# A change to a kernel

A Trainium2 kernel in raw Bass. Each change is traced through the code before it is run; then its result is given, and at the end why.

## The inputs

From the reference program:

~~~python
kernel_name = 'mk_flamingo_gated_d1_seqx_r4_95759a'
_drawn_inputs = setup_inputs
def setup_inputs(seed: int=0):
    np.random.seed(seed)
    _w = jnp.asarray
    def _rec_inputs():
        import jax
        import jax.numpy as jnp
        _rk = jax.random.key(seed)
        x = 7.22e-05 + 1 * jax.random.normal(jax.random.fold_in(_rk, 1), (16, 128, 512), jnp.float32)
        _lenS = 128 - jax.random.randint(jax.random.fold_in(_rk, 7), (16,), 0, max(1, 128 // 4) + 1, jnp.int32)
        _lenS2 = 128 - jax.random.randint(jax.random.fold_in(_rk, 8), (16,), 0, max(1, 128 // 4) + 1, jnp.int32)
        _ctx_2048P = jax.random.normal(jax.random.fold_in(_rk, 11), (16, 16, 512), jnp.float32)
        _ctx_2048c = jax.random.dirichlet(jax.random.fold_in(_rk, 511), 0.3 * jnp.ones((16,), jnp.float32), (16, 128))
        _ctx_2048t = jnp.einsum('bsk,bkd->bsd', _ctx_2048c, _ctx_2048P)
        _ctx_2048t = _ctx_2048t * jax.lax.rsqrt(jnp.mean(jnp.square(_ctx_2048t)) + 1e-12) * 0.953939
        ctx_2048 = 4.13588e-05 + 0.999923 * (_ctx_2048t + 0.3 * jax.random.normal(jax.random.fold_in(_rk, 611), (16, 128, 512), jnp.float32))
        _g = jax.random.normal(jax.random.fold_in(_rk, 9001), (2, 1), jnp.float32)
        _g = jnp.sign(_g) * jnp.maximum(jnp.abs(_g), 1.0) + (_g == 0) * 1.0
        g_xattn = _g[0]
        g_ffn = _g[1]
        return (x, ctx_2048, g_xattn, g_ffn)
    x, ctx_2048, g_xattn, g_ffn = _rec_inputs()
    def _L0_xattn_setup():
        import jax, jax.numpy as jnp
        import numpy as np
        N_HEAD = 8
        key = jax.random.key(seed)
        k1, k2, k3 = jax.random.split(key, 3)
        b, d, m = (4, 256, 512)
        c, n = (256, 512)
        q = jax.random.normal(k1, (b, d, m), dtype=jnp.float32)
        k = jax.random.normal(k2, (d // d * b, d, n), dtype=jnp.float32).reshape(b, d, n)
        v = jax.random.normal(k3, (b, c, n), dtype=jnp.float32)
        return {'q': q, 'k': k, 'v': v}
    _L0_xattn_all = _L0_xattn_setup()
    _L0_xattn_in = {k: v for k, v in _L0_xattn_all.items() if k in ()}
    del _L0_xattn_all
    def _L0_ffn_setup():
        import jax, jax.numpy as jnp
        import numpy as np
        B, S, H, E = (4, 512, 512, 8)
        key = jax.random.key(seed)
        k_x, k_wg, k_w, k_b = jax.random.split(key, 4)
        x = jax.random.normal(k_x, (B, S, H), dtype=jnp.float32)
        wg = jax.random.normal(k_wg, (H, E), dtype=jnp.float32) * (1.0 / np.sqrt(H))
        W = jax.random.normal(k_w, (E, H, H), dtype=jnp.float32) * (1.0 / np.sqrt(H))
        b = jax.random.normal(k_b, (E, H), dtype=jnp.float32) * 0.01
        return {'x': x, 'wg': wg, 'W': W, 'b': b}
    _L0_ffn_all = _L0_ffn_setup()
    _L0_ffn_in = {k: v for k, v in _L0_ffn_all.items() if k in ('wg', 'W', 'b')}
    del _L0_ffn_all
    return {'x': x, 'ctx_2048': ctx_2048, 'g_xattn': g_xattn, 'g_ffn': g_ffn, 'L0_ffn_wg': _L0_ffn_in['wg'], 'L0_ffn_W': _L0_ffn_in['W'], 'L0_ffn_b': _L0_ffn_in['b']}
def setup_inputs(seed=0):
    import zlib
    import numpy as np
    out = dict(_drawn_inputs(seed))
    spreads = {}
    factors = {'L0_ffn_b': 8.0}
    for name, (base, spread) in spreads.items():
        noise = np.random.default_rng([zlib.crc32(name.encode()), seed]).standard_normal(out[name].shape)
        drawn = base * np.exp(spread * noise) if base else spread * noise
        out[name] = jnp.asarray(drawn.astype(out[name].dtype))
    for name, factor in factors.items():
        out[name] = (out[name] * factor).astype(out[name].dtype)
    return out
~~~

## The kernel

This version passes the check below. Parts that the changes do not touch are left out, as marked.

~~~python
import concourse.bass as bass
from concourse import mybir
from contextlib import ExitStack
F32, BF16, I32, U32 = mybir.dt.float32, mybir.dt.bfloat16, mybir.dt.int32, mybir.dt.uint32
ALU = mybir.AluOpType
ACT = mybir.ActivationFunctionType
AX = mybir.AxisListType
NB, ROWS, DM = 16, 128, 512
NH, DH = 8, 16
NG, NJ = 2, 4
NC = DM // 128
STEPS = NG * NC
# ... lines 13 to 15 left out
KA = 128
EPS = 1e-5
NE = 8
NT = NB * ROWS
CAP = NT
NSLOT = NT // 128 + NE - 1
NONE = 2 * NT
# ... lines 23 to 34 stand in the diff
    def __init__(self, eng, sem):
        self.eng, self.sem, self.base, self.n = eng, sem, 0, 0
    def add(self, op):
        op.then_inc(self.sem, 1)
        self.n += 1
    def settle(self):
        self.eng.wait_ge(self.sem, self.base + self.n)
def wait(eng, sem, value):
    if not isinstance(value, int) or value > 0:
        eng.wait_ge(sem, value)
# ... lines 45 to 64 stand in the diff
        def sb(name, shape, dt=F32):
            return ctx.enter_context(nc.sbuf_tensor(name, shape, dt))
        def sem(name):
            return ctx.enter_context(nc.semaphore(name))
        parts_dram = nc.dram_tensor("parts_dram", [NB, 2, NP, ROWS, DM], BF16, kind="Internal").ap()
        recs_dram = nc.dram_tensor("recs_dram", [NT, REC], F32, kind="Internal").ap()
        table_dram = nc.dram_tensor("table_dram", [NE * CAP, 1], I32, kind="Internal").ap()
        table_blocks = table_dram.rearrange("(k p) o -> k (p o)", p=128)
        identity = sb("identity", [128, 128])
        earlier = sb("earlier", [128, 128], BF16)
# ... lines 75 to 77 left out
        gates = sb("gates", [128, 4])
# ... lines 79 to 82 left out
        expert_iota = sb("expert_iota", [128, NE])
        block_iota = sb("block_iota", [128, NE, NB])
# ... lines 85 to 91 stand in the diff
        xp_in = sb("xp_in", [128, DM])
        k_in = sb("k_in", [128, DM])
        v_in = sb("v_in", [128, NC, NG, NJ, DH])
        x_in = sb("x_in", [128, DM])
# ... lines 96 to 98 left out
        q_stack = sb("q_stack", [128, 2, NG, NJ, DM], BF16)
# ... lines 100 to 105 stand in the diff
        low_num = sb("low_num", [128, DM])
        high_num = sb("high_num", [128, DM])
        num = sb("num", [128, DM])
        den = sb("den", [128, DM])
# ... lines 110 to 116 stand in the diff
        rs1 = sb("rs1", [128, 3])
        st2 = sb("st2", [128, 6])
        mv2 = sb("mv2", [128, 2])
        rs2 = sb("rs2", [128, 3])
        logits = sb("logits", [128, NE])
# ... lines 122 to 127 left out
        gate_inv = sb("gate_inv", [128, 1])
        onehot = sb("onehot", [128, NE], BF16)
        place = sb("place", [128, NE])
# ... lines 131 to 134 left out
        count = sb("count", [128, NE])
# ... lines 136 to 149 left out
        slot_f = sb("slot_f", [128, 4])
        slot_block = sb("slot_block", [128, 1], I32)
        slot_expert = sb("slot_expert", [1, 128], I32)
        slot_tokens = sb("slot_tokens", [32, 128], I32)
        slot_tokens_f = sb("slot_tokens_f", [32, 128])
        token_cols = sb("token_cols", [128, 32], I32)
        ps_scores = ctx.enter_context(nc.psum_tensor("ps_scores", [128, 2, 2, DM], F32))
        ps_ring = ctx.enter_context(nc.psum_tensor("ps_ring", [128, 2, DM], F32))
        ps_pv = ctx.enter_context(nc.psum_tensor("ps_pv", [128, NG, DM], F32))
# ... lines 159 to 165 left out
        w_loaded = sem("w_loaded")
# ... lines 167 to 173 stand in the diff
        gates_ready = sem("gates_ready")
        ln1_stats, ln1_rstd, qn_ready = sem("ln1_stats"), sem("ln1_rstd"), sem("qn_ready")
        high_cast, mid_cast = sem("high_cast"), sem("mid_cast")
# ... lines 177 to 188 stand in the diff
        onehot_ready, dest_ready, gate_ready = sem("onehot_ready"), sem("dest_ready"), sem("gate_ready")
        dve_chain, pool_chain = sem("dve_chain"), sem("pool_chain")
        bias_in = sem("bias_in")
        slots_ready, expert_ready = sem("slots_ready"), sem("expert_ready")
        tokens_in, tokens_f, cols_ready = sem("tokens_in"), sem("tokens_f"), sem("cols_ready")
# ... lines 194 to 196 left out
        y_stored = [sem(f"y_stored{r}") for r in range(NREC)]
# ... lines 198 to 207 stand in the diff
            start = after_first() if after_first else None
# ... lines 209 to 221 left out
        def _(sp):
# ... lines 223 to 255 left out
            def load_shift(B, g):
                sp.wait_ge(shift_ready, B.b * 2 + (g + 1))
                for t in range(NP):
                    sp.dma_start(q_stack[KS + t:KS + t + 1, B.p, g].rearrange("o j (c m) -> o (j c) m", c=NC),
                                 shift_parts[:, g, t]).then_inc(shift_in[g], 16)
            def load_weights(B):
                n = NC * NE * DM // NB
                sp.dma_start(w_sb[:].rearrange("p c e n -> p (c e n)")[:, bass.ds(B.b * n, n)],
                             w_t[bass.ds(B.b, 1)].rearrange("o p n -> (o p) n")).then_inc(w_loaded, 16)
# ... lines 265 to 271 stand in the diff
            sp.dma_start(wg_sb[:].rearrange("p c e -> p (c e)"), wg_t).then_inc(consts_in, 16)
            load_values(Batch(0, 0))
            load_rows_keys(Batch(0, 1))
            sp.wait_ge(dve_const, DVE_CONSTS)
            for g in range(NG):
                load_stack(Batch(0, 0), g)
# ... lines 278 to 293 stand in the diff
                    load_stack(B.plus(2), 0)
                if not isinstance(B.b, int) or B.b + 4 < NB:
                    load_rows_keys(B.plus(4))
                if nxt:
                    load_shift(B.plus(1), 0)
# ... lines 299 to 306 stand in the diff
            sp.dma_start(bias_sb.rearrange("p e n -> p (e n)"), bias.partition_broadcast(128)).then_inc(bias_in, 16)
            store_record(Batch(7, 1))
        @block.gpsimd
        def _(pool):
            chain = Chain(pool, pool_chain)
            steps = [lambda: nc.gpsimd.memset(identity[:], 0.0),
                     lambda: nc.gpsimd.affine_select(out=identity[:], in_=identity[:], compare_op=ALU.not_equal, fill=1.0,
                                                     base=0, pattern=[[-1, 128]], channel_multiplier=1),
                     lambda: nc.gpsimd.memset(earlier[:], 1.0),
                     lambda: nc.gpsimd.affine_select(out=earlier[:], in_=earlier[:], compare_op=ALU.is_gt, fill=0.0,
                                                     base=0, pattern=[[1, 128]], channel_multiplier=-1),
# ... lines 318 to 362 left out
            def lows(B):
                for s in range(2):
                    pool.wait_ge(mid_cast, B.b * 2 + (s + 1))
                    nc.gpsimd.tensor_tensor(parts[:, s, 2], resid[:, s], parts[:, s, 1], ALU.subtract).then_inc(low_ready, 1)
# ... lines 367 to 369 left out
            def add_attention(B):
                pool.wait_ge(high_read, B.b + 1)
                chain.add(nc.gpsimd.tensor_tensor(num[:], low_num[:], high_num[:], ALU.add))
# ... lines 373 to 385 stand in the diff
                                        ALU.subtract).then_inc(shift_ready, 1)
            def store_tokens(B):
                pool.wait_ge(dest_ready, B.b + 1)
                stand_alone(pool)
                if isinstance(B.b, int) and B.b == 0:
                    pool.wait_ge(table_set, 16)
                pool.indirect_dma_start(table_dram, bass.IndirectOffsetOnAxis(ap=dest_i[:, 0:1], axis=0),
                                        token_i[:], None).then_inc(table_out, 16)
            for n in range(3):
# ... lines 395 to 398 left out
                if n == 0:
# ... lines 400 to 425 stand in the diff
            add_attention(last)
            rstd2(last)
            store_tokens(last)
            pool.wait_ge(slots_ready, 1)
            pool.wait_ge(table_out, 16 * NB)
# ... lines 431 to 437 stand in the diff
                                        bass.IndirectOffsetOnAxis(ap=token_cols[:, s:s + 1], axis=0),
# ... lines 439 to 453 left out
        def _(act):
            act.wait_ge(consts_in, 16 * 3)
            nc.scalar.activation(gates[:, 2:4], gates[:, 0:2], ACT.Tanh).then_inc(gates_ready, 1)
            def norm1(B):
                act.wait_ge(ln1_rstd, B.b + 1)
                wait(act, rest_ready, B.b * 2)
# ... lines 460 to 470 stand in the diff
                    wait(act, parts_out, B.b * 16)
                    nc.scalar.copy(parts[:, s, 0], src[:]).then_inc(high_cast, 1)
            def cast_mid(B):
                for s in range(2):
                    act.wait_ge(rest_ready, B.b * 2 + (s + 1))
                    nc.scalar.copy(parts[:, s, 1], resid[:, s]).then_inc(mid_cast, 1)
# ... lines 477 to 483 left out
            def sum_gate(B):
                act.wait_ge(top_ready, B.b + 1)
                nc.scalar.activation(gate_exp[:], logits[:], ACT.Exp, bias=neg_top[:],
                                     accum_out=gate_sum[:]).then_inc(gate_summed, 1)
# ... lines 488 to 499 left out
            def emit(B, prev, prev2, nxt, prep):
                for k in range(STEPS):
                    exps(B, k)
                    if k == 1 and prev:
# ... lines 504 to 526 stand in the diff
                wait(act, y_full, s - 1)
                nc.scalar.copy(xt[:, r % 2].rearrange("p c n -> p (c n)"), ps_xt[:, r % 2]).then_inc(f_xt_ready, 1)
# ... lines 529 to 533 left out
        def _(dve):
            chain = Chain(dve, dve_chain)
            steps = [lambda: nc.vector.memset(v_ones[:].rearrange("p a c g j d -> p (a c g j d)"), 1.0),
# ... lines 537 to 539 left out
                     lambda: nc.vector.memset(zeros[:], 0.0),
# ... lines 541 to 547 stand in the diff
                      lambda: nc.vector.tensor_scalar(low_gate[:], low_half[:], gates[:, 2:3], None, ALU.mult),
                      lambda: nc.vector.tensor_scalar(high_gate[:], high_half[:], gates[:, 2:3], None, ALU.mult),
# ... lines 550 to 556 left out
            for e in range(NE):
# ... lines 558 to 577 stand in the diff
            def mean1(B):
                chain.settle()
                stand_alone(dve)
                nc.vector.bn_aggr(mv1[:], st1[:]).then_inc(ln1_stats, 1)
            def turn_sums(B, g):
                if g == 0:
                    dve.wait_ge(low_read, B.b + 1)
                else:
                    dve.wait_ge(pv_done, B.b * STEPS + STEPS)
                nc.vector.transpose(den_turned[:, g], ps_pv[:, g]).then_inc((low_turned, high_turned)[g], 1)
            def invert_sums(B, g):
                dve.wait_ge((low_turned, high_turned)[g], B.b + 1)
                at = DH if g == 0 else 0
                chain.add(nc.vector.reciprocal(recip[:, g], den_turned[:, g].rearrange("p (t c) -> p t c", c=32)[:, :, at]))
            def spread_sums(g):
                chain.settle()
                to = 0 if g == 0 else DH
                chain.add(nc.vector.tensor_copy(recip_turned[:].rearrange("p (t c) -> p t c", c=32)[:, :, to:to + DH],
                                                recip[:, g].unsqueeze(2).to_broadcast([128, DM // 32, DH])))
            def turn_back(B):
                chain.settle()
                wait(dve, x1_done, B.b)
# ... lines 600 to 615 stand in the diff
                chain.settle()
                nc.vector.tensor_scalar(neg_top[:], top[:, 0:1], -1.0, None, ALU.mult).then_inc(top_ready, 1)
                chain.add(nc.vector.max_index(top_at[:], top[:], logits[:]))
            def expert_number(B):
                chain.settle()
                chain.add(nc.vector.tensor_copy(top_f[:], top_at[:, 0:1]))
# ... lines 622 to 632 stand in the diff
                chain.add(nc.vector.tensor_tensor(place[:], place[:], onehot[:], ALU.mult))
            def sum_places(B):
                chain.settle()
                chain.add(nc.vector.reduce_sum(dest_f[:], place[:], AX.X))
            def number_tokens(B):
                chain.settle()
                wait(dve, table_out, B.b * 16)
                chain.add(nc.vector.tensor_copy(dest_i[:], dest_f[:]))
                chain.add(nc.vector.tensor_copy(token_i[:], token_f[:]))
            def next_tokens(B):
                chain.settle()
                nc.vector.tensor_scalar(token_f[:], token_f[:], float(ROWS), None, ALU.add).then_inc(dest_ready, 1)
            def invert_gate(B):
                dve.wait_ge(gate_summed, B.b + 1)
# ... lines 647 to 653 stand in the diff
                mean1(Batch(0, n))
# ... lines 655 to 755 stand in the diff
                                                block_iota[:], ALU.is_gt),
# ... lines 757 to 768 left out
            ):
# ... lines 770 to 781 stand in the diff
                e = nc.vector.value_load(slot_expert[0:1, bass.ds(s, 1)],
                                         min_val=0, max_val=NE - 1)
                dve.wait_ge(y_full, s + 1)
                nc.vector.tensor_tensor(y_sum[r % 2], ps_y[:, r % 2],
                                        bias_sb[:, bass.ds(e, 1)].rearrange("p o n -> p (o n)"), ALU.add).then_inc(y_read, 1)
# ... lines 787 to 795 left out
            for s in range(NSLOT // NREC * NREC, NSLOT):
# ... lines 797 to 817 stand in the diff
                g, c = divmod(k, NC)
                if c == 0 and jp == 0:
                    pe.wait_ge(shift_in[g], B.b * 48 + 48)
                wait(pe, exp_done, B.b * (2 * STEPS) + (2 * k + jp - 1))
                for j in (2 * jp, 2 * jp + 1):
                    last = nc.tensor.matmul(ps_scores[:, jp, j % 2], k_stack[0:KA, B.p, g, j, c * 128:(c + 1) * 128],
                                            q_stack[0:KA, B.p, g, j], start=True, stop=True)
                last.then_inc(scores_ready, 1)
            def values(B, k):
                g, c = divmod(k, NC)
                pe.wait_ge(exp_done, B.b * (2 * STEPS) + (2 * k + 2))
                if k == 0:
# ... lines 830 to 911 stand in the diff
                pe.wait_ge(rec_in[r], i * 16 + 16)
                wait(pe, f_xt_ready, s - 1)
                for c in range(NC):
                    last = nc.tensor.transpose(ps_xt[:, r % 2, c * 128:(c + 1) * 128], recs_in[r][:, c * 128:(c + 1) * 128],
                                               identity[:])
                last.then_inc(f_xt_full, 1)
# ... lines 918 to 968 left out
~~~

## The check

Each version is built for the chip and then run in the instruction-level simulator with its race detector on. The run must end, and the outputs must be finite and agree with the reference within bounds. A version can fail by a data race, a semaphore race, a deadlock, NaN or inf, wrong values, a read of memory that it has not written, or a refusal by the build. The simulator fills memory that was never written with NaN and refuses most reads of bytes that still belong to an earlier tile.

## Change 1, to the kernel above

~~~diff
--- before.py
+++ after.py
@@ -23,12 +23,14 @@
 REC = 2 * DM + 4
 NREC = 4
 QTERM = [0, 0, 0, 1, 1, 2]
-RING_FIRST, RING_BATCH = 34, 37
-DVE_BATCH, POOL_BATCH = 17, 11
+RING_FIRST, RING_BATCH = 33, 34
+DVE_BATCH, POOL_BATCH = 15, 15
 class Batch:
     def __init__(self, i, p):
         self.i, self.p = i + p // 2, p % 2
         self.b = self.i * 2 + self.p
+    def known(self, b):
+        return isinstance(self.b, int) and self.b == b
     def plus(self, n):
         return Batch(self.i, self.p + n) if n >= 0 else Batch(self.i - 1, self.p + n + 2)
 class Chain:
@@ -45,20 +47,16 @@
 def stand_alone(eng):
     eng.nop(nofuse=True)
 class Turns:
-    def __init__(self, B, ahead, rows):
-        if isinstance(B.b, int) and B.b == 0:
-            self.full0 = self.read0 = self.odd = RING_FIRST
-        else:
-            self.full0 = B.b * RING_BATCH + (2 * RING_FIRST - RING_BATCH)
-            self.read0 = B.b * (RING_BATCH - 1) + (2 * RING_FIRST - RING_BATCH + 1)
-            self.odd = B.p * RING_BATCH + RING_BATCH
-        self.rows_at = (6 * NC + 1 if ahead else 0) if rows else None
+    def __init__(self, base):
+        self.base = base
+    def at(self, n):
+        return self.base + n
     def slot(self, n):
-        return (self.odd + n) % 2
-    def fulls(self, n):
-        return self.full0 + n
-    def reads(self, n):
-        return self.read0 + (n - (self.rows_at is not None and n > self.rows_at))
+        return (RING_FIRST + n) % 2
+    def free(self, n):
+        return self.base + (n - 1)
+def ring_of(B):
+    return Turns(B.b * RING_BATCH + RING_FIRST)
 def build(nc, x_rows, x_perm, k_perm, v_t, w_t, wg_t, bias, g_attn, g_ffn, out):
     ctx = ExitStack()
     with ctx:
@@ -85,7 +83,6 @@
         up_to = sb("up_to", [128, NE, NE])
         slot_iota = sb("slot_iota", [128, 1])
         zeros = sb("zeros", [NP, NJ * DM], BF16)
-        mark = sb("mark", [1, 1])
         none_i = sb("none_i", [128, 128], I32)
         wg_sb = sb("wg_sb", [128, NC, NE])
         w_sb = sb("w_sb", [128, NC, NE, DM])
@@ -100,6 +97,7 @@
         k_stack = sb("k_stack", [128, 2, NG, NJ, DM], BF16)
         v_ones = sb("v_ones", [128, 2, NC, NG, NJ, 2 * DH])
         neg_max = sb("neg_max", [128, NG, NJ, NC])
+        shift = sb("shift", [NJ * NC, NG, 128])
         shift_rest = sb("shift_rest", [NJ * NC, NG, 128])
         shift_parts = sb("shift_parts", [NJ * NC, NG, NP, 128], BF16)
         probs = sb("probs", [128, 2, NJ, DM])
@@ -110,7 +108,7 @@
         den_turned = sb("den_turned", [128, NG, DM])
         recip = sb("recip", [128, NG, DM // 32])
         recip_turned = sb("recip_turned", [128, DM])
-        rec = sb("rec", [128, REC])
+        rec = sb("rec", [128, 2, REC])
         xt = sb("xt", [128, 2, NC, 128])
         st1 = sb("st1", [128, 6])
         mv1 = sb("mv1", [128, 2])
@@ -167,7 +165,7 @@
         parts_out = sem("parts_out")
         stack_in = [[sem(f"stack_in{p}{g}") for g in range(NG)] for p in range(2)]
         shift_in = [sem(f"shift_in{g}") for g in range(NG)]
-        rec_out = sem("rec_out")
+        rec_out = [sem(f"rec_out{p}") for p in range(2)]
         table_out = sem("table_out")
         pool_const = sem("pool_const")
         dve_const = sem("dve_const")
@@ -177,12 +175,14 @@
         rest_ready, low_ready = sem("rest_ready"), sem("low_ready")
         v_ready = sem("v_ready")
         ring_full, ring_free = sem("ring_full"), sem("ring_free")
-        rows_taken = sem("rows_taken")
+        rows_full, rows_taken = sem("rows_full"), sem("rows_taken")
+        logits_full, logits_taken = sem("logits_full"), sem("logits_taken")
+        ranks_full, ranks_taken = sem("ranks_full"), sem("ranks_taken")
+        experts_full, tokens_full = sem("experts_full"), sem("tokens_full")
         shift_ready = sem("shift_ready")
         scores_ready, exp_done, pv_done = sem("scores_ready"), sem("exp_done"), sem("pv_done")
         low_read, high_read = sem("low_read"), sem("high_read")
         low_turned, high_turned = sem("low_turned"), sem("high_turned")
-        shift_rest_ready = sem("shift_rest_ready")
         recip_ready, x1_done = sem("recip_ready"), sem("x1_done")
         ln2_stats, ln2_rstd, xn2_ready = sem("ln2_stats"), sem("ln2_rstd"), sem("xn2_ready")
         top_ready, gate_summed = sem("top_ready"), sem("gate_summed")
@@ -198,10 +198,8 @@
         DVE_CONSTS = 18
         POOL_CONSTS = 13
         block = ctx.enter_context(nc.Block())
-        start_turns, end_turns = Turns(Batch(0, 0), True, False), Turns(Batch(7, 1), False, True)
-        start_turns.full0 = start_turns.read0 = start_turns.odd = 0
-        end_turns.full0, end_turns.read0 = end_turns.fulls(3), end_turns.reads(3)
-        end_turns.odd += 3
+        start_turns = Turns(0)
+        rows_bank, ranks_bank = ps_pv[:, 0], ps_pv[:, 1]
         def rounds(eng, emit, after_first=None):
             for n in range(2):
                 emit(Batch(n // 2, n % 2), n > 0, False, True, True)
@@ -265,7 +263,7 @@
             def store_record(B):
                 sp.wait_ge(gate_ready, B.b + 1)
                 stand_alone(sp)
-                sp.dma_start(recs_dram[bass.ds(B.b * ROWS, ROWS)], rec[:]).then_inc(rec_out, 16)
+                sp.dma_start(recs_dram[bass.ds(B.b * ROWS, ROWS)], rec[:, B.p]).then_inc(rec_out[B.p], 16)
             load_rows_keys(Batch(0, 0))
             sp.dma_start(gates[:, 0:1], g_attn.partition_broadcast(128)).then_inc(consts_in, 16)
             sp.dma_start(gates[:, 1:2], g_ffn.partition_broadcast(128)).then_inc(consts_in, 16)
@@ -278,16 +276,16 @@
             load_rows_keys(Batch(1, 0))
             for g in range(NG):
                 load_stack(Batch(0, 1), g)
-            for g in range(NG):
-                load_shift(Batch(0, 0), g)
+            load_shift(Batch(0, 0), 0)
             sp.wait_ge(pool_const, POOL_CONSTS)
             sp.dma_start(table_dram.rearrange("(k p) o -> k (p o)", p=128), none_i[:]).then_inc(table_set, 16)
             load_values(Batch(0, 1))
             load_rows_keys(Batch(1, 1))
             def emit(B, prev, prev2, nxt, prep):
+                load_weights(B)
+                load_shift(B, 1)
                 if prev2:
                     store_record(B.plus(-2))
-                load_weights(B)
                 stack = not isinstance(B.b, int) or B.b + 2 < NB
                 load_residual(B)
                 if stack:
@@ -299,8 +297,6 @@
                 if stack:
                     load_stack(B.plus(2), 1)
                     load_values(B.plus(2))
-                if nxt:
-                    load_shift(B.plus(1), 1)
             rounds(sp, emit)
             store_record(Batch(7, 0))
             sp.wait_ge(scores_ready, 2 * STEPS * NB)
@@ -373,13 +369,22 @@
                 chain.settle()
                 pool.wait_ge(recip_ready, B.b + 1)
                 pool.wait_ge(x_loaded, B.b * 16 + 16)
-                wait(pool, rec_out, B.b * 16)
+                wait(pool, rec_out[B.p], B.i * 16)
+                if not isinstance(B.b, int):
+                    stand_alone(pool)
                 chain.add(nc.gpsimd.tensor_tensor(num[:], num[:], den[:], ALU.mult))
                 chain.settle()
-                nc.gpsimd.tensor_tensor(rec[:, DM:2 * DM], num[:], x_in[:], ALU.add).then_inc(x1_done, 1)
-            def split_rest(B, g):
-                pool.wait_ge(shift_rest_ready, B.b * 2 + (g + 1))
+                nc.gpsimd.tensor_tensor(rec[:, B.p, DM:2 * DM], num[:], x_in[:], ALU.add).then_inc(x1_done, 1)
+            def split_maxima(B, g):
+                if g == 1:
+                    pool.wait_ge(ring_free, ring_of(B).at(1 if B.known(NB - 1) else 2))
+                else:
+                    pool.wait_ge(ring_free, start_turns.at(18) if B.known(0) else ring_of(B.plus(-1)).at(19))
                 stand_alone(pool)
+                chain.add(nc.gpsimd.tensor_copy(shift_parts[:, g, 0], shift[:, g]))
+                chain.settle()
+                chain.add(nc.gpsimd.tensor_tensor(shift_rest[:, g], shift[:, g], shift_parts[:, g, 0], ALU.subtract))
+                chain.settle()
                 chain.add(nc.gpsimd.tensor_copy(shift_parts[:, g, 1], shift_rest[:, g]))
                 chain.settle()
                 nc.gpsimd.tensor_tensor(shift_parts[:, g, 2], shift_rest[:, g], shift_parts[:, g, 1],
@@ -400,26 +405,25 @@
                     pool.wait_ge(dve_const, DVE_CONSTS)
                     copy_values(B)
                 if n == 1:
-                    split_rest(Batch(0, 0), 0)
+                    split_maxima(Batch(0, 0), 0)
             def emit(B, prev, prev2, nxt, prep):
                 if prep:
                     rstd1(B.plus(3))
-                if prev2:
-                    store_tokens(B.plus(-2))
+                split_maxima(B, 1)
                 if prev:
                     add_attention(B.plus(-1))
                 if prep:
                     rests(B.plus(3))
                 if prev:
                     rstd2(B.plus(-1))
+                if prev2:
+                    store_tokens(B.plus(-2))
                 if nxt:
-                    split_rest(B.plus(1), 0)
+                    split_maxima(B.plus(1), 0)
                 if prep:
                     lows(B.plus(3))
                 if nxt:
                     copy_values(B.plus(1))
-                    split_rest(B.plus(1), 1)
-            split_rest(Batch(0, 0), 1)
             rounds(pool, emit, lambda: (chain, chain.n, POOL_BATCH))
             last = Batch(7, 1)
             store_tokens(last.plus(-1))
@@ -431,7 +435,8 @@
             pool.indirect_dma_start(slot_tokens[:], None, table_blocks,
                                     bass.IndirectOffsetOnAxis(ap=slot_block[0:32, 0:1], axis=0),
                                     bounds_check=NE * CAP // 128 - 1, oob_is_err=False).then_inc(tokens_in, 16)
-            pool.wait_ge(rec_out, 16 * NB)
+            for p in range(2):
+                pool.wait_ge(rec_out[p], 16 * NB // 2)
             pool.wait_ge(cols_ready, 1)
             def gather(s, r):
                 pool.indirect_dma_start(recs_in[r], None, recs_dram,
@@ -460,11 +465,11 @@
                 nc.scalar.activation(qn[:], xp_in[:], ACT.Identity, bias=rs1[:, 2:3], scale=rs1[:, 1:2]).then_inc(qn_ready, 1)
             def norm2(B):
                 act.wait_ge(ln2_rstd, B.b + 1)
-                nc.scalar.activation(rec[:, 0:DM], rec[:, DM:2 * DM], ACT.Identity, bias=rs2[:, 2:3],
+                nc.scalar.activation(rec[:, B.p, 0:DM], rec[:, B.p, DM:2 * DM], ACT.Identity, bias=rs2[:, 2:3],
                                      scale=rs2[:, 1:2]).then_inc(xn2_ready, 1)
-            def take_rows(B, u, n):
-                act.wait_ge(ring_full, u.fulls(n + 1))
-                nc.scalar.copy(xt[:, 0].rearrange("p c n -> p (c n)"), ps_ring[:, u.slot(n)]).then_inc(rows_taken, 1)
+            def take_rows(B):
+                act.wait_ge(rows_full, B.b + 1)
+                nc.scalar.copy(xt[:, 0].rearrange("p c n -> p (c n)"), rows_bank).then_inc(rows_taken, 1)
             def cast_high(B):
                 for s, (src, ready, value) in enumerate(((qn, qn_ready, B.b + 1), (k_in, xk_in, B.b * 32 + 32))):
                     act.wait_ge(ready, value)
@@ -504,23 +509,23 @@
                         read_high(B.plus(-1))
                     if k == 1 and prep:
                         norm1(B.plus(3))
+                    if k == 1 and prev2:
+                        sum_gate(B.plus(-2))
                     if k == 2 and prep:
                         cast_high(B.plus(3))
-                    if k == 4 and prev:
+                    if k == 3 and prev:
                         norm2(B.plus(-1))
-                    if k == 5 and prev:
-                        u = Turns(B, nxt, prev)
-                        take_rows(B.plus(-1), u, u.rows_at)
+                    if k == 4 and prep:
+                        cast_mid(B.plus(3))
                     if k == 5:
                         read_low(B)
-                    if k == 4 and prep:
-                        cast_mid(B.plus(3))
-                    if k == 7 and prev:
-                        sum_gate(B.plus(-1))
+                    if k == 6 and prev:
+                        take_rows(B.plus(-1))
             rounds(act, emit)
+            sum_gate(Batch(7, 0))
             read_high(Batch(7, 1))
             norm2(Batch(7, 1))
-            take_rows(Batch(7, 1), end_turns, 0)
+            take_rows(Batch(7, 1))
             sum_gate(Batch(7, 1))
             def evacuate(s, r):
                 act.wait_ge(f_xt_full, s + 1)
@@ -541,7 +546,7 @@
                      lambda: nc.vector.memset(low_half[:], 0.0)]
             steps += [lambda j=j: nc.vector.memset(low_half[32 * j:32 * j + DH], 1.0) for j in range(NJ)]
             steps += [lambda: nc.vector.tensor_scalar(high_half[:], low_half[:], -1.0, 1.0, ALU.mult, ALU.add),
-                      lambda: nc.vector.memset(rec[:, 2 * DM:REC], 0.0),
+                      lambda: nc.vector.memset(rec[:, :, 2 * DM:REC], 0.0),
                       lambda: nc.vector.memset(rec_buf[:], 0.0),
                       lambda: nc.vector.memset(slot_tokens_f[:], float(NONE)),
                       lambda: nc.vector.tensor_copy(slot_tokens[:], slot_tokens_f[:]),
@@ -558,20 +563,15 @@
                 chain.add(nc.vector.memset(up_to[:, e, 0:e + 1], 1.0))
             chain.settle()
             dve.wait_ge(pool_const, POOL_CONSTS)
-            def maximum(B, u, n, k, c):
+            def maximum(u, n, k, c):
                 g, j = divmod(k, NJ)
-                dve.wait_ge(ring_full, u.fulls(n + 1))
+                dve.wait_ge(ring_full, u.at(n + 1))
                 nc.vector.tensor_reduce(neg_max[:, g, j, c:c + 1], ps_ring[:, u.slot(n)], AX.X, ALU.max,
                                         negate=True).then_inc(ring_free, 1)
-            def split_maxima(B, u, n, g):
-                src = ps_ring[0:NJ * NC, u.slot(n), 0:128]
-                dve.wait_ge(ring_full, u.fulls(n + 1))
+            def take_maxima(B, u, n, g):
+                dve.wait_ge(ring_full, u.at(n + 1))
                 wait(dve, shift_in[g], B.b * 48)
-                chain.add(nc.vector.tensor_copy(shift_parts[:, g, 0], src))
-                chain.settle()
-                nc.vector.tensor_tensor(shift_rest[:, g], src, shift_parts[:, g, 0], ALU.subtract).then_inc(ring_free, 1)
-                dve.wait_ge(ring_free, u.reads(n + 1))
-                nc.vector.memset(mark[:], 0.0).then_inc(shift_rest_ready, 1)
+                nc.vector.tensor_copy(shift[:, g], ps_ring[0:NJ * NC, u.slot(n), 0:128]).then_inc(ring_free, 1)
             def stats1(B):
                 dve.wait_ge(xk_in, B.b * 32 + 32)
                 chain.add(nc.vector.bn_stats(st1[:], xp_in[:]))
@@ -600,16 +600,16 @@
                 nc.vector.transpose(den[:], recip_turned[:]).then_inc(recip_ready, 1)
             def stats2(B):
                 dve.wait_ge(x1_done, B.b + 1)
-                chain.add(nc.vector.bn_stats(st2[:], rec[:, DM:2 * DM]))
+                chain.add(nc.vector.bn_stats(st2[:], rec[:, B.p, DM:2 * DM]))
             def mean2(B):
                 chain.settle()
                 stand_alone(dve)
                 nc.vector.bn_aggr(mv2[:], st2[:]).then_inc(ln2_stats, 1)
-            def take_logits(B, u, n):
-                dve.wait_ge(ring_full, u.fulls(n + 1))
-                nc.vector.tensor_copy(logits[:], ps_ring[:, u.slot(n), 0:NE]).then_inc(ring_free, 1)
-            def find_top(B, u, n):
-                dve.wait_ge(ring_free, u.reads(n + 1))
+            def take_logits(B):
+                dve.wait_ge(logits_full, B.b + 1)
+                nc.vector.tensor_copy(logits[:], rows_bank[:, 0:NE]).then_inc(logits_taken, 1)
+            def find_top(B):
+                dve.wait_ge(logits_taken, B.b + 1)
                 stand_alone(dve)
                 chain.add(nc.vector.max(top[:], logits[:]))
             def find_expert(B):
@@ -622,11 +622,11 @@
             def mark_expert(B):
                 chain.settle()
                 nc.vector.tensor_scalar(onehot[:], expert_iota[:], top_f[:], None, ALU.is_equal).then_inc(onehot_ready, 1)
-            def take_ranks(B, u, n):
-                dve.wait_ge(ring_full, u.fulls(n + 1))
-                chain.add(nc.vector.tensor_tensor(place[:], ps_ring[:, u.slot(n), 0:NE], count[:], ALU.add))
-                chain.settle()
-                nc.vector.tensor_tensor(count[:], count[:], ps_ring[:, u.slot(n), NE:2 * NE], ALU.add).then_inc(ring_free, 1)
+            def take_ranks(B, bank):
+                dve.wait_ge(ranks_full, B.b + 1)
+                chain.add(nc.vector.tensor_tensor(place[:], bank[:, 0:NE], count[:], ALU.add))
+                chain.settle()
+                nc.vector.tensor_tensor(count[:], count[:], bank[:, NE:2 * NE], ALU.add).then_inc(ranks_taken, 1)
             def mask_places(B):
                 chain.settle()
                 dve.wait_ge(onehot_ready, B.b + 1)
@@ -647,7 +647,7 @@
                 chain.add(nc.vector.reciprocal(gate_inv[:], gate_sum[:]))
             def store_gate(B):
                 chain.settle()
-                nc.vector.tensor_scalar(rec[:, 2 * DM:2 * DM + 1], gate_inv[:], gates[:, 3:4], None,
+                nc.vector.tensor_scalar(rec[:, B.p, 2 * DM:2 * DM + 1], gate_inv[:], gates[:, 3:4], None,
                                         ALU.mult).then_inc(gate_ready, 1)
             for n in range(2):
                 stats1(Batch(0, n))
@@ -655,101 +655,105 @@
             n = 0
             for k in range(STEPS):
                 for c in range(NC):
-                    maximum(Batch(0, 0), start_turns, n + c, k, c)
-                n += NC
-                if k % NC == NC - 1:
-                    split_maxima(Batch(0, 0), start_turns, n, k // NC)
+                    maximum(start_turns, n, k, c)
                     n += 1
+                    if (k, c) == (NC, 0):
+                        take_maxima(Batch(0, 0), start_turns, n, 0)
+                        n += 1
                 if k == NC - 1:
                     stats1(Batch(1, 0))
                     mean1(Batch(1, 0))
             def emit(B, prev, prev2, nxt, prep):
-                u, n = Turns(B, nxt, prev), 0
+                u, n = ring_of(B), 0
                 for k in range(STEPS):
                     for c in range(NC):
+                        at = k, c
                         if nxt:
-                            maximum(B.plus(1), u, n, k, c)
+                            maximum(u, n, k, c)
                             n += 1
-                        at = k, c
+                        if at == (0, 0):
+                            take_maxima(B, u, n, 1)
+                            n += 1
+                        if at == (NC, 0) and nxt:
+                            take_maxima(B.plus(1), u, n, 0)
+                            n += 1
                         if prep and at == (0, 0):
                             stats1(B.plus(3))
                         if prep and at == (0, 1):
                             mean1(B.plus(3))
                         if prev2:
-                            before = B.plus(-2)
-                            if at == (0, 0):
-                                mask_places(before)
+                            routed = B.plus(-2)
                             if at == (0, 1):
-                                sum_places(before)
+                                take_logits(routed)
                             if at == (0, 2):
-                                number_tokens(before)
+                                find_top(routed)
                             if at == (0, 3):
-                                next_tokens(before)
-                                invert_gate(before)
+                                find_expert(routed)
+                            if at == (1, 0):
+                                expert_number(routed)
+                            if at == (1, 1):
+                                mark_expert(routed)
+                            if at == (2, 0):
+                                invert_gate(routed)
+                            if at == (2, 1):
+                                store_gate(routed)
+                            if at == (3, 0):
+                                take_ranks(routed, ranks_bank)
+                            if at == (3, 1):
+                                mask_places(routed)
+                            if at == (3, 2):
+                                sum_places(routed)
+                            if at == (3, 3):
+                                number_tokens(routed)
+                            if at == (4, 1):
+                                next_tokens(routed)
+                        if prev:
+                            attended = B.plus(-1)
                             if at == (0, 3):
-                                store_gate(before)
-                        if prev:
-                            before = B.plus(-1)
+                                turn_sums(attended, 1)
                             if at == (1, 0):
-                                turn_sums(before, 1)
+                                invert_sums(attended, 1)
+                            if at == (1, 1):
+                                spread_sums(1)
                             if at == (1, 2):
-                                invert_sums(before, 1)
-                            if at == (1, 3):
-                                spread_sums(1)
-                            if at == (2, 0):
-                                turn_back(before)
+                                turn_back(attended)
+                            if at == (3, 1):
+                                stats2(attended)
                             if at == (3, 2):
-                                stats2(before)
-                            if at == (3, 3):
-                                mean2(before)
-                            if at == (6, 3):
-                                take_logits(before, u, n)
-                                n += 1
-                            if at == (7, 0):
-                                find_top(before, u, n - 2 if nxt else n - 1)
-                            if at == (7, 1):
-                                find_expert(before)
-                            if at == (7, 2):
-                                expert_number(before)
-                            if at == (7, 3):
-                                mark_expert(before)
-                        if at == (5, 3) and prev:
-                            n += 1
-                        if at == (6, 0):
+                                mean2(attended)
+                        if at == (5, 3):
                             turn_sums(B, 0)
                         if at == (6, 1):
                             invert_sums(B, 0)
                         if at == (6, 2):
                             spread_sums(0)
-                    if k % NC == NC - 1 and nxt:
-                        split_maxima(B.plus(1), u, n, k // NC)
-                        n += 1
-                if prev:
-                    take_ranks(B.plus(-1), u, n)
             rounds(dve, emit, lambda: (chain, chain.n, DVE_BATCH))
-            last, u = Batch(7, 1), end_turns
+            def choose(B):
+                take_logits(B)
+                find_top(B)
+                find_expert(B)
+                expert_number(B)
+                mark_expert(B)
+            def finish(B, bank):
+                invert_gate(B)
+                store_gate(B)
+                take_ranks(B, bank)
+                mask_places(B)
+                sum_places(B)
+                number_tokens(B)
+                next_tokens(B)
+            last = Batch(7, 1)
+            choose(last.plus(-1))
             turn_sums(last, 1)
             invert_sums(last, 1)
             spread_sums(1)
             turn_back(last)
-            def finish(B):
-                mask_places(B)
-                sum_places(B)
-                number_tokens(B)
-                next_tokens(B)
-                invert_gate(B)
-                store_gate(B)
-            finish(last.plus(-1))
+            finish(last.plus(-1), ps_ring[:, 0])
             stats2(last)
             mean2(last)
-            take_logits(last, u, 1)
-            find_top(last, u, 1)
-            find_expert(last)
-            expert_number(last)
-            mark_expert(last)
-            take_ranks(last, u, 2)
-            finish(last)
-            dve.wait_ge(ring_free, u.reads(3))
+            choose(last)
+            finish(last, ps_ring[:, 1])
+            dve.wait_ge(ranks_taken, NB)
             for step in (
                 lambda: nc.vector.scalar_tensor_tensor(counts_n[:], expert_iota[:], -float(CAP), count[:], ALU.mult, ALU.add),
                 lambda: nc.vector.tensor_tensor(fill[:], counts_n[:].unsqueeze(2).to_broadcast([128, NE, NB]),
@@ -770,12 +774,12 @@
                 chain.add(step())
                 chain.settle()
             nc.vector.tensor_copy(slot_block[:], slot_f[:, 2:3]).then_inc(slots_ready, 1)
-            dve.wait_ge(ring_full, u.fulls(4))
-            nc.vector.tensor_copy(slot_expert[:], ps_ring[0:1, u.slot(3), 0:128]).then_inc(expert_ready, 1)
+            dve.wait_ge(experts_full, 1)
+            nc.vector.tensor_copy(slot_expert[:], ps_ring[0:1, 0, 0:128]).then_inc(expert_ready, 1)
             dve.wait_ge(tokens_in, 16)
             nc.vector.tensor_copy(slot_tokens_f[:], slot_tokens[:]).then_inc(tokens_f, 1)
-            dve.wait_ge(ring_full, u.fulls(5))
-            nc.vector.tensor_copy(token_cols[:], ps_ring[:, u.slot(4), 0:32]).then_inc(cols_ready, 1)
+            dve.wait_ge(tokens_full, 1)
+            nc.vector.tensor_copy(token_cols[:], ps_ring[:, 1, 0:32]).then_inc(cols_ready, 1)
             dve.wait_ge(bias_in, 16)
             dve.wait_ge(expert_ready, 1)
             def combine(s, i, r):
@@ -797,21 +801,16 @@
                 combine(s, s // NREC, s % NREC)
         @block.tensor
         def _(pe):
-            def turn_free(B, u, n):
-                if u.rows_at is not None and u.rows_at == n - 2:
-                    pe.wait_ge(rows_taken, B.b)
-                else:
-                    wait(pe, ring_free, u.reads(n - 1))
             def scores_for_max(B, u, n, k, chunks=range(NC)):
                 g, j = divmod(k, NJ)
                 if j == 0 and 0 in chunks:
                     pe.wait_ge(stack_in[B.p][g], B.i * (16 * 10) + 16 * 10)
                 for c in chunks:
-                    turn_free(B.plus(-1), u, n + c)
+                    wait(pe, ring_free, u.free(n + c))
                     nc.tensor.matmul(ps_ring[:, u.slot(n + c)], q_stack[0:KA, B.p, g, j, c * 128:(c + 1) * 128],
                                      k_stack[0:KA, B.p, g, j], start=True, stop=True).then_inc(ring_full, 1)
             def turn_maxima(B, u, n, g):
-                pe.wait_ge(ring_free, u.reads(n))
+                pe.wait_ge(ring_free, u.free(max(n, 1)))
                 nc.tensor.transpose(ps_ring[0:NJ * NC, u.slot(n), 0:128], neg_max[:, g].rearrange("p j c -> p (j c)"),
                                     identity[:]).then_inc(ring_full, 1)
             def scores(B, k, jp):
@@ -830,82 +829,82 @@
                     pe.wait_ge(v_ready, B.b + 1)
                 if c == 0:
                     wait(pe, (low_turned, high_read)[g], B.b)
+                    if not isinstance(B.b, int) or B.b > 1:
+                        pe.wait_ge((logits_taken, ranks_taken)[g], B.b - 1)
                 for j in range(NJ):
                     last = nc.tensor.matmul(ps_pv[32 * j:32 * j + 32, g], v_ones[:, B.p, c, g, j], probs[:, k % 2, j],
                                             start=c == 0, stop=c == NC - 1)
                 last.then_inc(pv_done, 1)
-            def turn_rows(B, u, n):
+            def turn_rows(B):
                 pe.wait_ge(xn2_ready, B.b + 1)
-                turn_free(B.plus(1), u, n)
+                pe.wait_ge(low_turned, B.b + (1 if B.known(NB - 1) else 2))
                 for c in range(NC):
-                    last = nc.tensor.transpose(ps_ring[:, u.slot(n), c * 128:(c + 1) * 128], rec[:, c * 128:(c + 1) * 128],
+                    last = nc.tensor.transpose(rows_bank[:, c * 128:(c + 1) * 128], rec[:, B.p, c * 128:(c + 1) * 128],
                                                identity[:])
-                last.then_inc(ring_full, 1)
-            def route(B, u, n):
-                turn_free(B.plus(1), u, n)
+                last.then_inc(rows_full, 1)
+            def route(B):
                 pe.wait_ge(rows_taken, B.b + 1)
                 for c in range(NC):
-                    last = nc.tensor.matmul(ps_ring[:, u.slot(n), 0:NE], xt[:, 0, c], wg_sb[:, c], start=c == 0,
-                                            stop=c == NC - 1)
-                last.then_inc(ring_full, 1)
-            def rank(B, u, n):
+                    last = nc.tensor.matmul(rows_bank[:, 0:NE], xt[:, 0, c], wg_sb[:, c], start=c == 0, stop=c == NC - 1)
+                last.then_inc(logits_full, 1)
+            def rank(B, bank):
                 pe.wait_ge(onehot_ready, B.b + 1)
-                turn_free(B.plus(1), u, n)
                 for m, left in enumerate((earlier, ones_bf)):
-                    last = nc.tensor.matmul(ps_ring[:, u.slot(n), m * NE:(m + 1) * NE], left[:], onehot[:], start=True,
-                                            stop=True)
-                last.then_inc(ring_full, 1)
+                    last = nc.tensor.matmul(bank[:, m * NE:(m + 1) * NE], left[:], onehot[:], start=True, stop=True)
+                last.then_inc(ranks_full, 1)
             pe.wait_ge(pool_const, POOL_CONSTS)
             pe.wait_ge(dve_const, DVE_CONSTS)
             pe.wait_ge(consts_in, 16 * 3)
             n = 0
             for k in range(STEPS):
-                scores_for_max(Batch(0, 0), start_turns, n, k)
-                n += NC
-                if k % NC == NC - 1:
-                    turn_maxima(Batch(0, 0), start_turns, n, k // NC)
+                for c in range(NC):
+                    scores_for_max(Batch(0, 0), start_turns, n - c, k, (c,))
                     n += 1
+                    if (k, c) == (NC, 0):
+                        turn_maxima(Batch(0, 0), start_turns, n, 0)
+                        n += 1
             def emit(B, prev, prev2, nxt, prep):
-                u, n = Turns(B, nxt, prev), 0
+                u, n = ring_of(B), 0
                 for k in range(STEPS):
                     scores(B, k, 0)
                     if nxt:
                         scores_for_max(B.plus(1), u, n, k, (0,))
+                        n += 1
+                    if k == 0:
+                        turn_maxima(B, u, n, 1)
+                        n += 1
+                    if k == NC and nxt:
+                        turn_maxima(B.plus(1), u, n, 0)
+                        n += 1
                     scores(B, k, 1)
                     if nxt:
-                        scores_for_max(B.plus(1), u, n, k, (1, 2))
+                        scores_for_max(B.plus(1), u, n - 1, k, (1, 2))
+                        n += 2
                     if k > 0:
                         values(B, k - 1)
                     elif prev:
                         values(B.plus(-1), STEPS - 1)
+                    if k == 2 and prev2:
+                        pe.wait_ge(high_read, B.b)
+                        rank(B.plus(-2), ranks_bank)
+                    if k == 6 and prev:
+                        turn_rows(B.plus(-1))
                     if nxt:
-                        scores_for_max(B.plus(1), u, n, k, (3,))
-                        n += NC
-                    if k == 3 and nxt:
-                        turn_maxima(B.plus(1), u, n, 0)
-                        n += 1
-                    if k == 5 and prev:
-                        turn_rows(B.plus(-1), u, n)
-                        n += 1
-                    if k == 6 and prev:
-                        route(B.plus(-1), u, n)
-                        n += 1
-                    if k == 7 and nxt:
-                        turn_maxima(B.plus(1), u, n, 1)
+                        scores_for_max(B.plus(1), u, n - 3, k, (3,))
                         n += 1
                     if k == 7 and prev:
-                        rank(B.plus(-1), u, n)
+                        route(B.plus(-1))
             rounds(pe, emit)
-            last, u = Batch(7, 1), end_turns
+            last = Batch(7, 1)
             values(last, STEPS - 1)
-            turn_rows(last, u, 0)
-            route(last, u, 1)
-            rank(last, u, 2)
+            rank(last.plus(-1), ps_ring[:, 0])
+            turn_rows(last)
+            route(last)
+            rank(last, ps_ring[:, 1])
             pe.wait_ge(slots_ready, 1)
-            pe.wait_ge(ring_free, u.reads(3))
-            nc.tensor.transpose(ps_ring[0:1, u.slot(3), 0:128], slot_f[:, 3:4], identity[:]).then_inc(ring_full, 1)
+            nc.tensor.transpose(ps_ring[0:1, 0, 0:128], slot_f[:, 3:4], identity[:]).then_inc(experts_full, 1)
             pe.wait_ge(tokens_f, 1)
-            nc.tensor.transpose(ps_ring[:, u.slot(4), 0:32], slot_tokens_f[:], identity[0:32, 0:32]).then_inc(ring_full, 1)
+            nc.tensor.transpose(ps_ring[:, 1, 0:32], slot_tokens_f[:], identity[0:32, 0:32]).then_inc(tokens_full, 1)
             pe.wait_ge(expert_ready, 1)
             pe.wait_ge(w_loaded, 16 * NB)
             def turn_slot(s, i, r):
~~~

### Trace

1. The diff in order.
 - Constants: RING_FIRST 34→33, RING_BATCH 37→34, DVE_BATCH 17→15, POOL_BATCH 11→15. `Batch.known` is added.
 - `Turns` is rewritten: one `base`, `slot(n) = (RING_FIRST + n) % 2`, `free(n) = base + (n - 1)`. `ring_of(B)` has base `B.b * 34 + 33`, and `start_turns = Turns(0)`.
 - Buffers: `mark` goes, `shift` [16, 2, 128] is new, `rec` becomes [128, 2, REC].
 - Semaphores: `rec_out` becomes a pair. `rows_full`, `logits_full/taken`, `ranks_full/taken`, `experts_full` and `tokens_full` are new, and `shift_rest_ready` goes.
 - Banks: `rows_bank = ps_pv[:, 0]` and `ranks_bank = ps_pv[:, 1]`.
 - SP: `load_shift(B, 1)` moves to the batch itself, and records are stored from `rec[:, B.p]`.
 - Pool: `split_maxima` takes over the three-way split from `shift`, and `store_tokens` moves later.
 - ACT: `take_rows` reads `rows_bank`; `norm2`, `take_rows` and `sum_gate` shift position.
 - DVE: `take_maxima` copies to `shift`, routing is delayed to two batches later, and the tail is rewritten.
 - PE: `turn_free` becomes `u.free`, maxima turns move, and rows, logits and ranks leave the ring.

2. Chain constants. Old Pool adds per batch included one per `split_rest`, twice. `split_maxima` has three `chain.add` calls, twice, so 11 + 4 = 15. The old DVE `split_maxima` had one add, twice, and `take_maxima` has none, so 17 − 2 = 15. Both agree.

3. Ring counts. The start loop has 8 × 4 maxima plus one turn at (k, c) = (4, 0), which gives 33 = RING_FIRST. A middle batch has 32 maxima plus turns at (0, 0) and (4, 0), which gives 34. The last batch has one turn only. PE and DVE place the turns alike: in a batch the maximum n = 0, the turn n = 1, and later the maximum n = 17 and the turn n = 18. In the start the turn is n = 17. Pool's `start_turns.at(18)`, `ring_of(...).at(19)` and `at(2)` therefore name the increments after those copies. For the last batch the turn is n = 0, and `at(1)` matches.

4. Ring banks within a batch. PE waits `u.free(n) = base + n - 1`, so every read before index n − 1 is complete. That is right when fills n − 1 and n use different banks and n − 2 shares n's bank. Inside one `Turns`, `slot` alternates, so it holds. Between batches, n = 33 has slot 66 % 2 = 0 and the next n = 0 has slot 33 % 2 = 1. RING_BATCH is even, so alternation survives there.

5. Does alternation also survive from the start to batch 0? `start_turns` uses the same `slot`, which ignores `base`. Start n = 0 is in slot 33 % 2 = 1, n = 31 in slot 0, and n = 32 in slot 65 % 2 = 1. Batch 0 has base 33, and its n = 0 is in slot 33 % 2 = 1. Fills 32 and 33 are consecutive and both go to `ps_ring[:, 1]`. The old code set `start_turns.odd = 0` with RING_FIRST 34, so fill 33 was in slot 1 and fill 34 in slot 0; that parity setting is gone.

6. What must PE see before fill 33? The line is `wait(pe, ring_free, u.free(n + c))`, with u.free(0) = 33 − 1 = 32. `ring_free` reaches 32 when DVE has finished reads 0 to 31. Read 32, `maximum(start_turns, 32, 7, 3)`, is the increment to 33. It starts only after `ring_full >= 33`, when PE's fill 32 has completed. PE's wait for 32 is therefore met without it, and fill 33 may overwrite slot 1 while `tensor_reduce` reads it.

7. Could another wait on PE cover read 32? Before fill 33 PE runs `scores(B, 0, 0)`. It waits `shift_in[0] >= 48`, and exp_done at −1 is skipped. The shift load needs `shift_ready >= 1`, from Pool's `split_maxima(Batch(0, 0), 0)`, which waits ring_free 18 only. SP issues it after the stack loads of batch 1, whose printed producers are ACT casts and Pool lows, not DVE's k = 7 reduction. Pool's n == 1 turn comes before its n == 2 turn, and even the statistics of Batch(1, 0) are issued after k = 3 on DVE, long before read 32. Next, `stack_in[1][0]` also carries only loads. `rounds` is partly left out, but its printed body begins with `emit(Batch(0, 0), ...)` for PE. No printed line orders read 32 before fill 33. The write by TensorE and the read by VectorE share one bank and all four quadrants, and the Trainium skill's PSUM page says such overlapping accesses by two engines are a collision that hardware does not arbitrate.

8. Does DVE's in-order queue help? It orders DVE reads among themselves; PE learns of them only through the semaphore. The following turn, n = 1, waits `free(1)` = 33, which does cover read 32, but it is issued after fill 33. The missing order concerns exactly one pair.

9. The shared `ps_pv` banks. `turn_rows` waits `low_turned >= B.b + 2`, so DVE's read of bank 0 for the next batch is done. ACT's low read is at k = 5 before `take_rows` at k = 6; DVE's `transpose` follows `low_read`. The next bank-0 `values` waits `logits_taken >= B.b - 1`, which covers the logits of batch B − 2. Bank 1: `rank(B − 2)` at k = 2 waits `high_read >= B.b`; `turn_sums(…, 1)` reads bank 1 for the previous batch. `high_turned` itself is not awaited there, but `onehot_ready` for B − 2 comes from DVE's (1, 1), after (0, 3) where `turn_sums(attended, 1)` was issued, and `mark_expert` begins with `chain.settle()`. `invert_sums` at (1, 0) waits `high_turned` before that, so the order is carried by `onehot_ready`.

10. Records. `rec` is paired by `B.p`, the writer waits `rec_out[B.p] >= B.i * 16`, and each parity's store adds 16. For B.i = 1 this asks for the store of the same parity's first batch. `shift` is written by `take_maxima` before Pool reads it; reuse is gated by `shift_in[g] >= B.b * 48`, after the splits.

11. Forecast. The new counts and bank sharing close, but the passage from start to batch 0 puts two consecutive fills in one ring bank behind a wait one read too low. The pair is unordered in every run, so a race report between PE's fill 33 and DVE's read 32 is expected first.

Verdict before the run: it fails with a data race (chance of passing: 6 in 100).

### Result

The version failed with a data race.

~~~text
PsumBankConflict: PSUM bank conflict (core 0): DVE READ(ps_ring) and the earlier PE WRITE(ps_ring) both use PSUM bank 5, partitions 0-31, and nothing orders them: the earlier instruction is PE instruction #36 and engine DVE is only synchronized with PE instructions through #33.
Prior Instruction I-3845 :  PE Matmult wait:S[ring_free]>=32 out=[dt.float32@ps_ring_set+512:[[1024, 128], [1, 512]]] in=[dt.bfloat16@k_stack_set+4096:[[8192, 128], [1, 512]], dt.bfloat16@q_stack_set+4096:[[8192, 128], [1, 128]]] start_tensor_calc=True stop_tensor_calc=True tile_size=(128, 128) tile_position=(0, 0)  update:S[ring_full]++1
Current Instruction I-2316 : DVE TensorReduce wait:S[ring_full]>=33 out=[dt.float32@neg_max_set+31:[[32, 128], [1, 1]]] in=[dt.float32@ps_ring_set+512:[[1024, 128], [1, 512]]] op=AluOpType.max axis=AxisListType.X negate=True  update:S[ring_free]++1
~~~

## Trying a fix

Steps 5 and 6 found it: DVE's read with `ring_full` at 33 and PE's fill with `ring_free` at 32 share bank 5. The `slot` parity set it off. The start turns need parity 0, batches `RING_FIRST`; a stricter wait would leave two successive fills in one bank.

~~~diff
--- before.py
+++ after.py
@@ -53,5 +53,6 @@
         return self.base + n
     def slot(self, n):
-        return (RING_FIRST + n) % 2
+        first = 0 if isinstance(self.base, int) and self.base == 0 else RING_FIRST
+        return (first + n) % 2
     def free(self, n):
         return self.base + (n - 1)
~~~

Start fill 32 now takes slot 0 and batch 0's fill 0 takes slot 1, whose previous reader is read 31, covered by the wait for 32. PE and DVE both use `slot`, and no count or space changes. The risk is a second fault hidden behind this early one, in the shared `ps_pv` banks, the delayed routing or left-out waits; the printed orders there appear closed. Chance of passing: 80 in 100.

The patched version passed the check.

The run confirms that separate start and batch parities clear the conflict and that no further fault shows under the check; the patched version was not run on a chip. It does not test the bank-sharing arguments one by one. The patch cures the fault: it adds no wait and gives up neither overlap nor any part of the change. The parity could equally be set where `start_turns` is made, as the old kernel did.

## Why change 1 failed

The rule is in the code: a fill guarded by `free(n)` may leave the read just before it still running, so that guard is enough only if consecutive fills alternate slots, across two `Turns` objects as well as within one. Before the change, `start_turns.odd = 0` together with the even RING_FIRST of 34 kept the alternation over the passage into batch 0.

A chip can be harmed too: the Trainium skill's PSUM page says that a TensorE write and a VectorE read on one bank and quadrant at the same time are not arbitrated, and that colliding reads mostly return wrong data.

The trace in hindsight. Steps 5 and 6 decided it. The counts of 33 and 34 and the chain constants of 15 recount. Step 7 rested partly on left-out lines of `rounds` and the loading code; the message settles that doubt, since PE's fill 33 ran before DVE's read 32, which no PE wait on that read would have allowed. The closings in steps 9 and 10 are not tested by this failure, but the patched version keeps those lines of the `ps_pv` and `rec` sharing and passes.

To carry over. When a change to a two-slot ring alters its prologue length or drops a parity field, compute the slot of the prologue's last fill and of the first loop fill, and compare the reuse wait with the read that still holds that slot.
